# A change to a kernel

A Trainium2 kernel in raw Bass. Each change is traced through the code before it is run; then its result is given, and at the end why.

## The inputs

The reference program's inputs, by name, type and shape:

~~~text
L0_attn_data: float32 [8, 256, 512]
L0_attn_weight: float32 [512, 512]
L0_attn_mask: int32 [512, 512]
L0_ffn_W: float32 [512, 512]
L0_ffn_bias: float32 [512]
L0_ffn_A: float32 [16, 16, 512]
L0_ffn_Bf: float32 [16, 512, 16]
L0_ffn_coeffs: float32 [16]
L0_ffn_scales: float32 [16]
L1_attn_Wq_down: float32 [512, 64]
L1_attn_Wq_up: float32 [64, 512]
L1_attn_Wq_rope: float32 [512, 8192]
L1_attn_Wkv_down: float32 [512, 64]
L1_attn_Wk_up: float32 [64, 512]
L1_attn_Wv_up: float32 [64, 512]
L1_attn_Wk_rope: float32 [512, 64]
L1_attn_Wo: float32 [512, 512]
L1_ffn_w_gate_up: float32 [2752, 512]
L1_ffn_w_down: float32 [512, 1376]
~~~

## The kernel

This version passes the check below. Parts that the changes do not touch are left out, as marked.

~~~python
import concourse.bass as bass
from concourse import mybir
from contextlib import ExitStack
F32 = mybir.dt.float32
F32R = mybir.dt.float32r
I32 = mybir.dt.int32
ALU = mybir.AluOpType
ACT = mybir.ActivationFunctionType
AXX = mybir.AxisListType.X
P = 128
TOK, D = 2048, 512
NT = TOK // P
G = 4
GT = NT // G
GW = GT * P
DC = D // P
S = 256
# ... lines 18 to 20 left out
NI = -(-I_FF // P)
PW = 3 * D // 2
CW = 3 * D
L0_AT = 8 * CW
H = 128
HD, ROPE = 4, 64
# ... lines 27 to 29 left out
EX = 3 * HD
# ... lines 31 to 33 left out
def split_products(nc, out, hi_w, lo_w, hi_x, lo_x, first, last):
    nc.tensor.matmul(out, hi_w, hi_x, start=first, stop=False)
    nc.tensor.matmul(out, lo_w, hi_x, start=False, stop=False)
    return nc.tensor.matmul(out, hi_w, lo_x, start=False, stop=last)
def build(nc, x, wT, mwT, maskT, a_er, b_er, coef, scal, bias, ffw, wdown, wqu, wku, wvu, wrope, wo, out):
    ctx = ExitStack()
    with ctx:
        def sem(name):
            return ctx.enter_context(nc.semaphore(name))
        def sbuf(stack, name, shape, dt):
            return stack.enter_context(nc.sbuf_tensor(name, shape, dt))
        x_mid = nc.dram_tensor("x_mid", (NT, P, D), F32).ap()
        exq = nc.dram_tensor("exq", (H, EX, TOK), F32).ap()
        exk = nc.dram_tensor("exk", (H, EX, TOK), F32).ap()
        att = nc.dram_tensor("att", (H, HD + 1, TOK), F32).ap()
        psum = ctx.enter_context(nc.psum_tensor("psum", [P, 8 * 512], F32))
        def bank(n):
            return psum[:, 512 * n:512 * n + 512]
# ... lines 52 to 60 left out
        WH = sbuf(set_a, "WH", [P, NI * CW], F32R)
        WL = sbuf(set_a, "WL", [P, NI * CW], F32R)
# ... lines 63 to 77 left out
        XTH = sbuf(set_a, "XTH", [P, DC, GW], F32R)
        XTL = sbuf(set_a, "XTL", [P, DC, GW], F32R)
        HH = sbuf(set_a, "HH", [P, 2, GW], F32R)
        HL = sbuf(set_a, "HL", [P, 2, GW], F32R)
        XN = sbuf(set_a, "XN", [P, 2, D], F32)
        RAW = sbuf(set_a, "RAW", [P, 2, CW // 2], F32)
        spread = sbuf(set_a, "spread", [P, DC, P], F32)
        SG = sbuf(set_a, "SG", [P, GW], F32)
        HF = sbuf(set_a, "HF", [P, GW], F32)
        set_a.close()
        set_b = ExitStack()
        XAH = sbuf(set_b, "XAH", [P, DC, TOK], F32R)
        XAL = sbuf(set_b, "XAL", [P, DC, TOK], F32R)
        K1 = sbuf(set_b, "K1", [P, 2, TOK], F32R)
        K2 = sbuf(set_b, "K2", [P, TOK], F32R)
        X1 = sbuf(set_b, "X1", [P, G, 2, GW], F32R)
        X2 = sbuf(set_b, "X2", [P, G, 2, GW], F32R)
        WRH = sbuf(set_b, "WRH", [P, 2, DC * P], F32R)
        WRL = sbuf(set_b, "WRL", [P, 2, DC * P], F32R)
        NM = sbuf(set_b, "NM", [8, 2, P], F32R)
        PB = sbuf(set_b, "PB", [P, 2, 4 * 512], F32)
        WRAW = sbuf(set_b, "WRAW", [P, 2, DC * P], F32)
        VST = sbuf(set_b, "VST", [P, NT, 2, 32], F32)
        VA = sbuf(set_b, "VA", [P, NT, D], F32)
# ... lines 102 to 112 stand in the diff
        b_el = X1[:, 2:4, :, :].rearrange("p a b n -> p (a b) n")
        set_b.close()
        x_loaded, setup_loaded, setup_done = sem("x_loaded"), sem("setup_loaded"), sem("setup_done")
        wts = dict((n, sem(n)) for n in ("w_ready", "b_ready", "cnt_ready", "cnt_sum", "keep_ready", "upd_done",
                                         "weff_done", "mw_done", "wh_done", "bias_bc", "ident0", "ident_done",
                                         "consts_done"))
        def half(W, n):
            return W[:, L0_AT + n * DC * D:L0_AT + (n + 1) * DC * D]
        with nc.Block() as block:
            @block.sync
            def _(sp):
                for dst, src in ((s_coef[:, :], coef), (s_scal[:, :], scal), (s_b[:, :, :], b_er),
                                 (s_a[:, :, :], a_er), (s_wT[:, :], wT), (s_bias[:, :], bias),
                                 (s_mask[:, :], maskT), (s_mw[:, :], mwT)):
                    sp.dma_start(dst, src).then_inc(setup_loaded, 16)
                for g in range(G):
                    sp.dma_start(X[:, GT * g:GT * (g + 1), :],
                                 x[GT * g:GT * (g + 1)].rearrange("t p d -> p t d")).then_inc(x_loaded, 16)
            @block.gpsimd
            def _(pool):
                nc.gpsimd.memset(ident[:, :], 0.0).then_inc(wts["ident0"], 1)
                pool.wait_ge(wts["ident0"], 1)
                nc.gpsimd.affine_select(out=ident[:, :], in_=ident[:, :], compare_op=ALU.not_equal, fill=1.0, base=0,
                                        pattern=[[-1, P]], channel_multiplier=1).then_inc(wts["ident_done"], 1)
            @block.vector
            def _(dve):
# ... lines 139 to 144 left out
                nc.vector.tensor_tensor(s_coef[:, :], s_coef[:, :], s_scal[:, :], ALU.mult).then_inc(wts["w_ready"], 1)
                dve.wait_ge(wts["w_ready"], 1)
                for k in range(2):
                    nc.vector.tensor_scalar(s_b[:, k, :], s_b[:, k, :], s_coef[:, k:k + 1], None,
                                            ALU.mult).then_inc(wts["b_ready"], 1)
# ... lines 150 to 152 left out
                nc.vector.tensor_scalar(bias_half[:, :], bank(5), 0.5, None, ALU.mult).then_inc(setup_done, 1)
# ... lines 154 to 158 left out
                nc.vector.tensor_tensor(m3, m3, s_keep[:, :].unsqueeze(2).broadcast_to([P, DC * D // MB, MB]),
                                        ALU.mult).then_inc(wts["mw_done"], 1)
# ... lines 161 to 165 left out
                nc.vector.tensor_tensor(half(WL, 1), s_mw[:, :], half(WH, 1), ALU.subtract).then_inc(setup_done, 1)
                dve.wait_ge(wts["wh_done"], 2)
                nc.vector.tensor_tensor(half(WL, 0), s_wT[:, :], half(WH, 0), ALU.subtract).then_inc(setup_done, 1)
            @block.scalar
            def _(act):
                act.wait_ge(wts["mw_done"], 1)
                nc.scalar.copy(half(WH, 1), s_mw[:, :]).then_inc(wts["wh_done"], 1)
                act.wait_ge(wts["weff_done"], DC)
                nc.scalar.copy(half(WH, 0), s_wT[:, :]).then_inc(wts["wh_done"], 1)
            @block.tensor
            def _(pe):
                pe.wait_ge(setup_loaded, 8 * 16)
                pe.wait_ge(wts["consts_done"], 2 + P // MB)
                nc.tensor.matmul(bank(5), s_ones[:, :], s_bias[:, :], start=True, stop=True).then_inc(wts["bias_bc"], 1)
                pe.wait_ge(wts["cnt_ready"], 1)
                nc.tensor.matmul(bank(4)[:, 0:DC * D // MB], s_bd[:, :], s_cnt[:, :], start=True,
                                 stop=True).then_inc(wts["cnt_sum"], 1)
                pe.wait_ge(wts["b_ready"], 2)
                for c in range(DC):
                    for k in range(2):
                        last = nc.tensor.matmul(bank(c), s_a[:, k, P * c:P * (c + 1)], s_b[:, k, :], start=(k == 0),
                                                stop=(k == 1))
                    last.then_inc(wts["upd_done"], 1)
# ... lines 189 to 195 left out
        def moments(dve, s, n, srcs):
            for t in range(GT):
                nc.vector.bn_stats(stat[:, t, :], srcs[t]).then_inc(s["stat_step"], 1)
            dve.wait_ge(s["stat_step"], n * (2 * GT) + GT)
            dve.sem_inc(s["waited"], 1)
            for t in range(GT):
                nc.vector.bn_aggr(mv[:, t, :], stat[:, t, :]).then_inc(s["stat_step"], 1)
            dve.wait_ge(s["stat_step"], n * (2 * GT) + 2 * GT)
            nc.vector.tensor_scalar(veps[:, :], mv[:, :, 1], EPS, None, ALU.add).then_inc(s["var"], 1)
        def offsets(dve, s, n):
            dve.wait_ge(s["rstd"], n + 1)
            nc.vector.scalar_tensor_tensor(out=nbias[:, :], in0=mv[:, :, 0], scalar=-1.0, in1=rstd[:, :],
                                           op0=ALU.mult, op1=ALU.mult).then_inc(s["stats"], 1)
        def inverse_root(pool, s, n):
            pool.wait_ge(s["var"], n + 1)
            if n > 0:
                pool.wait_ge(s["normed"], GT * n)
            nc.gpsimd.tensor_tensor(rstd[:, :], veps[:, :], minus_half[:, :], ALU.pow).then_inc(s["rstd"], 1)
        def normalise(act, s, n, group, t, src, dst, wait_slot):
            act.wait_ge(s["stats"], group + 1)
            if wait_slot:
                act.wait_ge(s["transposed"], n - 1)
            nc.scalar.activation(dst, src, ACT.Identity, bias=nbias[:, t:t + 1],
                                 scale=rstd[:, t:t + 1]).then_inc(s["normed"], 1)
        def transpose(pe, s, n, t, src, wait_bank):
            pe.wait_ge(s["normed"], n + 1)
            if wait_bank is not None:
                pe.wait_ge(s["low"], wait_bank)
            for c in range(DC):
                last = nc.tensor.transpose(tp_bank(t)[:, P * c:P * (c + 1)], src[:, P * c:P * (c + 1)], ident[:, :])
            last.then_inc(s["transposed"], 1)
        def chunks(ap):
            return ap.rearrange("p (c n) -> p c n", c=DC)
        def high_half(act, s, n, t, dst):
            act.wait_ge(s["transposed"], n + 1)
            nc.scalar.copy(dst, chunks(tp_bank(t))).then_inc(s["high"], 1)
        def low_half(dve, s, m, t, dst, high):
            dve.wait_ge(s["high"], m + 1)
            nc.vector.tensor_tensor(dst, chunks(tp_bank(t)), high, ALU.subtract).then_inc(s["low"], 1)
# ... lines 235 to 238 left out
        def linear_pe(pe, s, m, w):
            def product(t):
# ... lines 241 to 243 left out
                for c in range(DC):
                    wh, wl = (half(W, w)[:, D * c:D * (c + 1)] for W in (WH, WL))
                    last = split_products(nc, bank(t), XTH[:, c, P * t:P * (t + 1)], XTL[:, c, P * t:P * (t + 1)], wh,
# ... lines 247 to 280 left out
        def gate_up(pe, s, m, g, i):
# ... lines 282 to 286 left out
            for k in range(2):
                for c in range(DC):
                    a = i * CW + k * D + c * P
                    last = split_products(nc, bank(4 + 2 * (i % 2) + k), WH[:, a:a + P], WL[:, a:a + P], XTH[:, c, :],
                                          XTL[:, c, :], c == 0, c == DC - 1)
            last.then_inc(s["gate_up"], 1)
        def down(pe, s, m, g, i, wait_banks):
# ... lines 294 to 297 left out
            for t in range(GT):
                hh, hl = (W[:, i % 2, P * t:P * (t + 1)] for W in (HH, HL))
                last = split_products(nc, bank(t), hh, hl, WH[:, a:a + D], WL[:, a:a + D], i == 0, i == NI - 1)
# ... lines 301 to 335 left out
        def ffn_dve(dve, s, m, g, ln, n, T, T_next, ahead, prior):
            for i in range(NI):
# ... lines 338 to 350 left out
                nc.vector.tensor_tensor(HL[:, i % 2, :], HF[:, :], HH[:, i % 2, :],
                                        ALU.subtract).then_inc(s["hidden_low"], 1)
            order = [("low", 0), ("low", 1), ("res", 0), ("res", 1), ("res", 2), ("low", 2), ("low", 3), ("res", 3)]
            for what, t in order:
                if what == "low" and ahead:
                    low_half(dve, s, m + (t + 4), t, xt(XTL, t), xt(XTH, t))
                elif what == "res":
                    dve.wait_ge(s["products"], m + (t + 1))
# ... lines 359 to 361 left out
        def load_pieces(sp, s, todo, raw_in):
            for n, (src, _, width, _) in enumerate(todo):
                if n >= 2:
                    sp.wait_ge(s["raw_read"], n - 1)
                sp.dma_start(RAW[:, n % 2, 0:width], src).then_inc(raw_in[n % 2], 16)
        def split_piece(pool, s, raw_in, n, piece):
            _, a, width, chunk = piece
            raw = RAW[:, n % 2, 0:width]
            pool.wait_ge(raw_in[n % 2], 16 * (n // 2 + 1))
            nc.gpsimd.tensor_scalar(WH[:, a:a + width], raw, 1.0, 1.0, ALU.mult, ALU.mult).then_inc(s["raw_high"], 1)
            pool.wait_ge(s["raw_high"], n + 1)
            nc.gpsimd.tensor_tensor(WL[:, a:a + width], raw, WH[:, a:a + width], ALU.subtract).then_inc(s["raw_read"], 1)
# ... lines 374 to 379 left out
        LAYERS = (0, 1, 0)
        FF0 = len(LAYERS) * NT
        LG = len(LAYERS) * G
        with nc.Block() as block:
            @block.sync
            def _(sp):
                load_pieces(sp, sa, todo, raw_in)
                for g in range(G):
                    sp.wait_ge(sa["residual"], FF0 + GT * (g + 1))
                    sp.dma_start(x_mid[GT * g:GT * (g + 1)].rearrange("t p d -> p t d"),
                                 X[:, GT * g:GT * (g + 1), :]).then_inc(sa["stored"], 16)
                sp.wait_ge(sa["stored"], 16 * G)
            @block.gpsimd
            def _(pool):
                inverse_root(pool, sa, 0)
                for n in range(LG):
                    inverse_root(pool, sa, n + 1)
                    if n * CW < L0_AT:
                        for k in (2 * n, 2 * n + 1):
                            split_piece(pool, sa, raw_in, k, todo[k])
                pool.wait_ge(sa["products"], FF0)
                for k in range(2 * L0_AT // CW, len(todo)):
                    split_piece(pool, sa, raw_in, k, todo[k])
                for n in range(LG + 1, LG + G):
                    inverse_root(pool, sa, n)
            @block.tensor
            def _(pe):
                for t in range(GT):
                    transpose(pe, sa, t, t, XN[:, t % 2, :], None)
                for layer, w in enumerate(LAYERS):
                    m0 = layer * NT
                    if layer == 0:
                        linear_pe(pe, sa, 0, w)
                    with pe.Fori(int(layer == 0), G) as g:
                        linear_pe(pe, sa, g * GT + m0, w)
                with pe.Fori(0, G - 1) as g:
                    ffn_pe(pe, sa, g * GT + FF0, g, g * GT + (FF0 + GT), True)
                ffn_pe(pe, sa, FF0 + NT - GT, G - 1, 0, False)
            @block.scalar
            def _(act):
                for t in range(GT):
                    normalise(act, sa, t, 0, t, X[:, t, :], XN[:, t % 2, :], t >= 2)
                    high_half(act, sa, t, t, xt(XTH, t))
                for layer, w in enumerate(LAYERS):
                    m0 = layer * NT
                    with act.Fori(0, G) as g:
                        linear_act(act, sa, g * GT + m0, g + G * layer, (g + 1) % G * GT)
                with act.Fori(0, G - 1) as g:
                    ffn_act(act, sa, g * GT + FF0, g, g * GT + (FF0 + GT), g + (LG + 1), g * GT + GT, True)
                ffn_act(act, sa, FF0 + NT - GT, G - 1, 0, 0, 0, False)
            @block.vector
            def _(dve):
# ... lines 432 to 440 left out
                for layer, w in enumerate(LAYERS):
                    m0, last = layer * NT, layer == len(LAYERS) - 1
                    bias_at = None if w else (layer // 2) * NT
                    with dve.Fori(0, G - int(last)) as g:
                        linear_dve(dve, sa, g * GT + m0, g + G * layer, g * GT, (g + 2) % G * GT,
                                   None if bias_at is None else g * GT + bias_at)
                    if last:
                        linear_dve(dve, sa, m0 + NT - GT, G * layer + G - 1, NT - GT, None, bias_at + NT - GT)
                with dve.Fori(0, G - 1) as g:
                    ffn_dve(dve, sa, g * GT + FF0, g, g * GT + (FF0 + GT), g + (LG + 1), g * GT, g * GT + GT, True,
                            g * GT + (FF0 + 2 * GT - NT))
                ffn_dve(dve, sa, FF0 + NT - GT, G - 1, 0, 0, NT - GT, 0, False, 0)
        sb = dense_sems("b_")
        sp1 = dict((n, sem("p_" + n)) for n in ("w_loaded", "wd_high", "wd_low", "c_ps", "k_ps", "c_sb", "k_high",
                                                "k_low", "ex_ps", "ex_high", "ex_low", "v_copied"))
        x_in = [sem(f"x_in{n}") for n in range(2)]
        ex_stored = [sem(f"ex_stored{n}") for n in range(4)]
# ... lines 458 to 597 stand in the diff
        ex_in = [sem(f"m_ex_in{n}") for n in range(G)]
        row_in = [sem(f"m_row_in{n}") for n in range(2)]
        sums_out = [sem(f"m_sums_out{n}") for n in range(G)]
        TURN = 8
        TURNS = UNITS // TURN
        ST = (psum[:, 0:1024], psum[:, 1024:2048])
        MX = (bank(4), bank(5))
        QR = bank(6)
        AUX = bank(7)
        PVO, TR = AUX[:, 0:S], AUX[0:8, S:S + P]
        def active(i, k, lag):
# ... lines 609 to 611 left out
        def wait_unit(eng, s, i, k, lag, per, off):
            if active(i, k, lag):
                eng.wait_ge(s, count(i, k, lag, per, off))
        def wait_dma(eng, sems, i, k, lag, per):
            n = len(sems)
            if active(i, k, lag):
                eng.wait_ge(sems[(k - lag) % n], i * (TURN // n * per) + ((k - lag) // n + 1) * per)
# ... lines 619 to 630 left out
        def sync_step(sp, i, k):
            tg, pair = k % G, i * 2 + k // G
            if active(i, k, 0):
                if tg == 0 and more_pairs(i, k):
                    sp.wait_ge(m["wr_low"], i * 2 + (k // G + 1))
                    sp.dma_start(WRAW[:, (k // G + 1) % 2, :], wrope[bass.ds(i * 2 + (k // G + 1), 1)].rearrange(
                        "a p n -> p (a n)")).then_inc(m["wraw_loaded"], 16)
                wait_unit(sp, m["scores"], i, k, 4, 2, 2)
# ... lines 639 to 645 left out
            if active(i, k, 2):
                wait_unit(sp, m["neg_max"], i, k, 2, 1, 1)
# ... lines 648 to 650 left out
            if active(i, k, 4):
                wait_unit(sp, m["pv_out"], i, k, 4, 1, 1)
                p4, t4 = (i * 2 + (k - 4) // G), (k - 4) % G
                for j in range(4):
                    h, b = j // 2, j % 2
                    c0 = GW * t4 + S * b
                    sp.dma_start(att[bass.ds(p4 * 2 + h, 1), :, c0:c0 + S],
                                 OSB[32 * j:32 * j + HD + 1, k % G, :]).then_inc(sums_out[k % G], 16)
# ... lines 659 to 670 left out
        def split_rope(pool, i, k, w, n):
            pool.wait_ge(m["wraw_loaded"], (n + 1) * 16)
            if not isinstance(i, int) or TURN * i + k > 0:
                pool.wait_ge(m["q_ps"], count(i, k, 0, 1, 0))
            pool.sem_inc(m["waited"], 1)
            nc.gpsimd.tensor_scalar(WRH[:, w, :], WRAW[:, w, :], 1.0, 1.0, ALU.mult,
                                    ALU.mult).then_inc(m["wr_high"], 1)
            pool.wait_ge(m["wr_high"], n + 1)
            nc.gpsimd.tensor_tensor(WRL[:, w, :], WRAW[:, w, :], WRH[:, w, :], ALU.subtract).then_inc(m["wr_low"], 1)
        def pe_step(pe, i, k):
            tg, w = k % G, k // G
            def maxima(j):
# ... lines 683 to 686 left out
                for q in range(2):
                    last = nc.tensor.matmul(MX[j % 2][:, S * q:S * (q + 1)],
                                            X1[0:KM, t1, h, S * b + P * q:S * b + P * (q + 1)],
                                            K1[0:KM, h, GW * t1 + S * b:GW * t1 + S * (b + 1)], start=True, stop=True)
                last.then_inc(m["mx_ps"], 1)
            def queries(cs):
                for c in cs:
                    a = P * c
                    last = split_products(nc, QR, WRH[:, w, a:a + P], WRL[:, w, a:a + P],
# ... lines 696 to 718 left out
            if active(i, k, 3):
# ... lines 720 to 722 left out
                for h in range(2):
                    wait_unit(pe, m["exps"], i, k, 4, 2, h + 1)
                    for b in range(2):
                        for kt in range(2):
# ... lines 727 to 731 left out
                            last = nc.tensor.matmul(o, K2[:, ks], X2[:, t3, h, qs], start=False, stop=True)
                    last.then_inc(m["scores"], 1)
            if active(i, k, 4):
# ... lines 735 to 739 left out
                for kt in range(2):
                    for j in range(4):
                        h, b = j // 2, j % 2
                        last = nc.tensor.matmul(PVO[32 * j:32 * (j + 1), :], VST[:, GT * t4 + 2 * b + kt, h, :],
                                                PB[:, k % 2, 512 * j + S * kt:512 * j + S * (kt + 1)], start=(kt == 0),
                                                stop=(kt == 1))
                last.then_inc(m["pv"], 1)
        def act_step(act, i, k):
# ... lines 748 to 752 left out
            if active(i, k, 0):
# ... lines 754 to 756 left out
                nc.scalar.copy(X2[ROPE:P, tg, 0, :], QR[0:ROPE, :]).then_inc(m["q_high1"], 1)
                nc.scalar.copy(X1[0:ROPE, tg, 1, :], QR[ROPE:P, :])
                nc.scalar.copy(X2[ROPE:P, tg, 1, :], QR[ROPE:P, :]).then_inc(m["q_high"], 1)
# ... lines 760 to 765 left out
        def dve_step(dve, i, k):
# ... lines 767 to 774 left out
            if active(i, k, 0):
                wait_unit(dve, m["q_high1"], i, k, 0, 1, 1)
                nc.vector.tensor_tensor(X2[0:ROPE, tg, 0, :], QR[0:ROPE, :], X1[0:ROPE, tg, 0, :], ALU.subtract)
                wait_unit(dve, m["q_high"], i, k, 0, 1, 1)
                nc.vector.tensor_tensor(X2[0:ROPE, tg, 1, :], QR[ROPE:P, :], X2[ROPE:P, tg, 1, :],
                                        ALU.subtract).then_inc(m["q_low"], 1)
            if active(i, k, 4):
                wait_unit(dve, m["pv"], i, k, 4, 1, 1)
                wait_dma(dve, sums_out, i, k, 8, 64)
                nc.vector.tensor_copy(OSB[:, k % G, :], PVO).then_inc(m["pv_out"], 1)
        with nc.Block() as block:
# ... lines 786 to 812 stand in the diff
        wo_cols = [(0, PW), (PW, 2 * PW), (2 * PW, DC * D)]
        ctodo = [(wo[:, a:b], L0_AT + a, b - a, None) for a, b in wo_cols]
        NWO = len(ctodo)
        ctodo += [p for i in range(NI) for p in pieces(i)]
        NUM = (XN[:, 0, :], XN[:, 1, :], SG[:, :])
        DEN = (bias_half[:, :], HF[:, :])
        o = dict((n, sem("o_" + n)) for n in ("zeros", "spread", "recip", "factor", "quotient"))
        num_in = [sem(f"o_num_in{n}") for n in range(3)]
        den_in = [sem(f"o_den_in{n}") for n in range(2)]
        def ot(W, Z, g):
            return Z[:, :, :] if g % 2 == 0 else half(W, 1).rearrange("p (c n) -> p c n", c=DC)
        with nc.Block() as block:
            @block.sync
            def _(sp):
                load_pieces(sp, sc, ctodo, craw_in)
                for g in range(G):
                    sp.wait_ge(sc["residual"], NT + GT * (g + 1))
                    sp.dma_start(out[GT * g:GT * (g + 1)].rearrange("t p d -> p t d"),
                                 X[:, GT * g:GT * (g + 1), :]).then_inc(sc["stored"], 16)
                sp.wait_ge(sc["stored"], 16 * G)
            @block.gpsimd
            def _(pool):
                nc.gpsimd.memset(spread[:, :, :], 0.0).then_inc(o["zeros"], 1)
                pool.wait_ge(o["zeros"], 1)
                for c in range(DC):
                    v = spread[:, c, :].rearrange("p (h d) -> p h d", d=HD)
                    nc.gpsimd.affine_select(out=v, in_=v, compare_op=ALU.not_equal, fill=1.0, base=-c * P // HD,
                                            pattern=[[-1, P // HD], [0, HD]],
                                            channel_multiplier=1).then_inc(o["spread"], 1)
                for k, piece in enumerate(ctodo):
                    if k == NWO + 12:
                        inverse_root(pool, sc, 0)
                    if k == NWO + 2 * L0_AT // CW:
                        pool.wait_ge(sc["products"], NT)
                    split_piece(pool, sc, craw_in, k, piece)
                for n in range(1, G):
                    inverse_root(pool, sc, n)
            @block.tensor
            def _(pe):
                def factors(g):
                    pe.wait_ge(o["recip"], g + 1)
                    for c in range(DC):
                        n = DC * g + c
                        if n >= GT:
                            pe.wait_ge(o["quotient"], n - GT + 1)
                        nc.tensor.matmul(bank(4 + c), spread[:, c, :], DEN[g % 2], start=True,
                                         stop=True).then_inc(o["factor"], 1)
                pe.wait_ge(o["spread"], DC)
                factors(0)
                pe.wait_ge(sc["raw_read"], NWO)
# ... lines 863 to 873 stand in the diff
                                                  c == DC - 1)
                        last.then_inc(sc["products"], 1)
                for t in range(GT):
                    transpose(pe, sc, t, t, XN[:, t % 2, :], None)
                with pe.Fori(0, G - 1) as g:
                    ffn_pe(pe, sc, g * GT + NT, g, g * GT + GT, True)
                ffn_pe(pe, sc, 2 * NT - GT, G - 1, 0, False)
            @block.scalar
            def _(act):
                def load_den(g):
                    if g >= 2:
                        act.wait_ge(o["factor"], DC * (g - 1))
                    act.dma_start(DEN[g % 2], att[:, HD, GW * g:GW * (g + 1)]).then_inc(den_in[g % 2], 16)
                def load_num(n):
                    g, c = n // DC, n % DC
                    if n >= 3:
                        act.wait_ge(sc["low"], n - 2)
                    act.dma_start(NUM[n % 3], att[32 * c:32 * (c + 1), 0:HD, GW * g:GW * (g + 1)]
                                  ).then_inc(num_in[n % 3], 16)
# ... lines 893 to 896 left out
                for g in range(G):
                    act.dma_start(X[:, GT * g:GT * (g + 1), :], x_mid[GT * g:GT * (g + 1)].rearrange("t p d -> p t d")
                                  ).then_inc(sc["loaded"], 16)
                for n in range(G * DC):
# ... lines 901 to 903 left out
                    act.wait_ge(o["quotient"], n + 1)
                    if g >= 2:
                        act.wait_ge(sc["products"], GT * (g - 1))
                    nc.scalar.copy(ot(WH, XTH, g)[:, c, :], NUM[n % 3]).then_inc(sc["high"], 1)
                    if 1 <= n and n + 2 < G * DC:
                        load_num(n + 2)
                for t in range(GT):
                    normalise(act, sc, t, 0, t, X[:, t, :], XN[:, t % 2, :], t >= 2)
                    high_half(act, sc, t, t, xt(XTH, t))
                with act.Fori(0, G - 1) as g:
                    ffn_act(act, sc, g * GT + NT, g, g * GT + GT, g + 1, g * GT + GT, True)
                ffn_act(act, sc, 2 * NT - GT, G - 1, 0, 0, 0, False)
            @block.vector
            def _(dve):
                def invert(g):
                    dve.wait_ge(den_in[g % 2], 16 * (g // 2 + 1))
                    nc.vector.reciprocal(DEN[g % 2], DEN[g % 2]).then_inc(o["recip"], 1)
# ... lines 921 to 937 stand in the diff
                        add_projection(g - 1, c)
                add_projection(G - 1, 0)
                add_projection(G - 1, 1)
                dve.wait_ge(sc["residual"], GT)
                moments(dve, sc, 0, [X[:, t, :] for t in range(GT)])
                offsets(dve, sc, 0)
                add_projection(G - 1, 2)
                add_projection(G - 1, 3)
                for t in range(GT):
                    low_half(dve, sc, NT + t, t, xt(XTL, t), xt(XTH, t))
                with dve.Fori(0, G - 1) as g:
                    ffn_dve(dve, sc, g * GT + NT, g, g * GT + GT, g + 1, g * GT, g * GT + GT, True, g * GT + 2 * GT)
                ffn_dve(dve, sc, 2 * NT - GT, G - 1, 0, 0, NT - GT, 0, False, 0)
_ORDER = ("x", "wT", "mwT", "maskT", "a_er", "b_er", "coef", "scal", "bias", "ffw", "wdown", "wqu", "wku", "wvu",
          "wrope", "wo")
def kernel(**inputs):
# ... lines 954 to 958 left out
    def rows(w):
# ... lines 960 to 998 left out
~~~

## The check

Each version is built for the chip and then run in the instruction-level simulator with its race detector on. The run must end, and the outputs must be finite and agree with the reference within bounds. A version can fail by a data race, a semaphore race, a deadlock, NaN or inf, wrong values, a read of memory that it has not written, or a refusal by the build. The simulator fills memory that was never written with NaN and refuses most reads of bytes that still belong to an earlier tile.

## Change 1, to the kernel above

~~~diff
--- before.py
+++ after.py
@@ -102,11 +102,11 @@
         OSB = sbuf(set_b, "OSB", [P, G, S], F32)
         WUP = sbuf(set_b, "WUP", [P, 2, D], F32)
         MXS = sbuf(set_b, "MXS", [P, 2, 8], F32)
+        b_xn = sbuf(set_b, "b_xn", [P, 2, D], F32)
+        b_wdh = sbuf(set_b, "b_wdh", [P, DC, 2 * P], F32R)
+        b_wdl = sbuf(set_b, "b_wdl", [P, DC, 2 * P], F32R)
         b_x = PB[:, :, :].rearrange("p a (t d) -> p a t d", t=GT)
-        b_xn = WRAW
         b_wd = VST[:, :, :, :].rearrange("p a b c -> p (a b c)")
-        b_wdh = WRH[:, :, :].rearrange("p a (b n) -> p (a b) n", n=2 * P)
-        b_wdl = WRL[:, :, :].rearrange("p a (b n) -> p (a b) n", n=2 * P)
         b_c = OSB[:, 0:2, :].rearrange("p a b -> p (a b)")
         b_kt = X2[:, 0, 0, :]
         b_eh = X1[:, 0:2, :, :].rearrange("p a b n -> p (a b) n")
@@ -458,140 +458,136 @@
         NEX = 2 * DC
         NOUT = NEX + GT
         NSLOT = 4
+        def all_stored(eng):
+            for n in range(NSLOT):
+                eng.wait_ge(ex_stored[n], 16 * 3 * NEX * G // NSLOT)
         def ex_bank(n):
             return bank((2 + n) % 4)
-        with nc.Block() as block:
-            @block.gpsimd
-            def _(pool):
-                for g in range(G):
-                    inverse_root(pool, sb, g)
-            @block.sync
-            def _(sp):
-                def load_x(g):
-                    if g >= 2:
-                        sp.wait_ge(sb["normed"], GT * (g - 1))
-                    sp.dma_start(b_x[:, g % 2, :, :], x_mid[GT * g:GT * (g + 1)].rearrange("t p d -> p t d")
-                                 ).then_inc(x_in[g % 2], 16)
-                load_x(0)
-                for dst, src in ((b_wd, wdown), (WUP[0:ROPE, 0, :], wqu), (WUP[ROPE:P, 0, :], wku),
-                                 (WUP[ROPE:P, 1, :], wvu)):
-                    sp.dma_start(dst, src).then_inc(sp1["w_loaded"], 16)
-                load_x(1)
-                for g in range(G):
-                    if g + 2 < G:
-                        load_x(g + 2)
-                    for n in range(NEX):
-                        c, eh, el = n % DC, b_eh[:, n % NSLOT, :], b_el[:, n % NSLOT, :]
-                        ex, rows = (exq, ((0, eh), (1, eh), (2, el))) if n < DC else (exk, ((0, eh), (2, eh), (1, el)))
-                        for r, src in rows:
-                            sp.wait_ge(sp1["ex_high" if src is eh else "ex_low"], NEX * g + n + 1)
-                            sp.dma_start(ex[32 * c:32 * (c + 1), HD * r:HD * (r + 1), GW * g:GW * (g + 1)],
-                                         src.bitcast(F32)).then_inc(ex_stored[n % NSLOT], 16)
-                for n in range(NSLOT):
-                    sp.wait_ge(ex_stored[n], 16 * 3 * NEX * G // NSLOT)
-            @block.vector
-            def _(dve):
-                def x_moments(g):
-                    dve.wait_ge(x_in[g % 2], 16 * (g // 2 + 1))
-                    moments(dve, sb, g, [b_x[:, g % 2, t, :] for t in range(GT)])
-                def x_low(n):
-                    low_half(dve, sb, n, n % GT, XAL[:, :, P * n:P * (n + 1)], XAH[:, :, P * n:P * (n + 1)])
-                x_moments(0)
-                offsets(dve, sb, 0)
-                dve.wait_ge(sp1["wd_high"], 1)
-                nc.vector.tensor_tensor(b_wdl, b_wd.rearrange("p (c n) -> p c n", c=DC), b_wdh,
-                                        ALU.subtract).then_inc(sp1["wd_low"], 1)
-                x_moments(1)
-                for n in range(GT):
-                    x_low(n)
-                for g in range(G):
-                    dve.wait_ge(sp1["k_high"], g + 1)
-                    nc.vector.tensor_tensor(K2[ROPE:P, GW * g:GW * (g + 1)], bank(1)[ROPE:P, :], b_kt[ROPE:P, :],
-                                            ALU.subtract).then_inc(sp1["k_low"], 1)
+        def project_pool(pool):
+            for g in range(G):
+                inverse_root(pool, sb, g)
+        def project_sync(sp):
+            def load_x(g):
+                if g >= 2:
+                    sp.wait_ge(sb["normed"], GT * (g - 1))
+                sp.dma_start(b_x[:, g % 2, :, :], x_mid[GT * g:GT * (g + 1)].rearrange("t p d -> p t d")
+                             ).then_inc(x_in[g % 2], 16)
+            load_x(0)
+            for dst, src in ((b_wd, wdown), (WUP[0:ROPE, 0, :], wqu), (WUP[ROPE:P, 0, :], wku),
+                             (WUP[ROPE:P, 1, :], wvu)):
+                sp.dma_start(dst, src).then_inc(sp1["w_loaded"], 16)
+            load_x(1)
+            for g in range(G):
+                if g + 2 < G:
+                    load_x(g + 2)
+                for n in range(NEX):
+                    c, eh, el = n % DC, b_eh[:, n % NSLOT, :], b_el[:, n % NSLOT, :]
+                    ex, rows = (exq, ((0, eh), (1, eh), (2, el))) if n < DC else (exk, ((0, eh), (2, eh), (1, el)))
+                    for r, src in rows:
+                        sp.wait_ge(sp1["ex_high" if src is eh else "ex_low"], NEX * g + n + 1)
+                        sp.dma_start(ex[32 * c:32 * (c + 1), HD * r:HD * (r + 1), GW * g:GW * (g + 1)],
+                                     src.bitcast(F32)).then_inc(ex_stored[n % NSLOT], 16)
+            all_stored(sp)
+        def project_dve(dve):
+            def x_moments(g):
+                dve.wait_ge(x_in[g % 2], 16 * (g // 2 + 1))
+                moments(dve, sb, g, [b_x[:, g % 2, t, :] for t in range(GT)])
+            def x_low(n):
+                low_half(dve, sb, n, n % GT, XAL[:, :, P * n:P * (n + 1)], XAH[:, :, P * n:P * (n + 1)])
+            x_moments(0)
+            offsets(dve, sb, 0)
+            dve.wait_ge(sp1["wd_high"], 1)
+            nc.vector.tensor_tensor(b_wdl[:, :, :], b_wd.rearrange("p (c n) -> p c n", c=DC), b_wdh[:, :, :],
+                                    ALU.subtract).then_inc(sp1["wd_low"], 1)
+            x_moments(1)
+            for n in range(GT):
+                x_low(n)
+            for g in range(G):
+                dve.wait_ge(sp1["k_high"], g + 1)
+                nc.vector.tensor_tensor(K2[ROPE:P, GW * g:GW * (g + 1)], bank(1)[ROPE:P, :], b_kt[ROPE:P, :],
+                                        ALU.subtract).then_inc(sp1["k_low"], 1)
+                if g + 1 < G:
+                    dve.wait_ge(sb["normed"], GT * (g + 1))
+                    offsets(dve, sb, g + 1)
+                for n in range(NEX):
+                    k = NEX * g + n
+                    dve.wait_ge(sp1["ex_high"], k + 1)
+                    if k >= NSLOT:
+                        dve.wait_ge(ex_stored[n % NSLOT], 48 * (k // NSLOT))
+                    nc.vector.tensor_tensor(b_el[:, n % NSLOT, :], ex_bank(n), b_eh[:, n % NSLOT, :],
+                                            ALU.subtract).then_inc(sp1["ex_low"], 1)
+                    if n % 2 and g + 1 < G:
+                        x_low(GT * (g + 1) + n // 2)
+                if g + 2 < G:
+                    x_moments(g + 2)
+        def project_act(act):
+            def x_normalise(n):
+                normalise(act, sb, n, n // GT, n % GT, b_x[:, n // GT % 2, n % GT, :], b_xn[:, n % 2, :], n >= 2)
+            def x_high(n):
+                high_half(act, sb, n, n % GT, XAH[:, :, P * n:P * (n + 1)])
+            act.wait_ge(sp1["w_loaded"], 16 * 4)
+            nc.scalar.copy(b_wdh[:, :, :], b_wd.rearrange("p (c n) -> p c n", c=DC)).then_inc(sp1["wd_high"], 1)
+            for n in range(GT):
+                x_normalise(n)
+                x_high(n)
+            for g in range(G):
+                at = slice(GW * g, GW * (g + 1))
+                act.wait_ge(sp1["c_ps"], g + 1)
+                nc.scalar.copy(b_c, bank(0)).then_inc(sp1["c_sb"], 1)
+                act.wait_ge(sp1["k_ps"], g + 1)
+                if g > 0:
+                    act.wait_ge(sp1["k_low"], g)
+                nc.scalar.copy(b_kt[ROPE:P, :], bank(1)[ROPE:P, :])
+                nc.scalar.copy(K2[0:ROPE, at], bank(1)[0:ROPE, :])
+                nc.scalar.copy(K1[0:ROPE, 0, at], bank(1)[0:ROPE, :])
+                nc.scalar.copy(K1[0:ROPE, 1, at], bank(1)[0:ROPE, :]).then_inc(sp1["k_high"], 1)
+                for n in range(NEX):
+                    k = NEX * g + n
+                    act.wait_ge(sp1["ex_ps"], NOUT * g + n + 1)
+                    if k >= NSLOT:
+                        act.wait_ge(ex_stored[n % NSLOT], 48 * (k // NSLOT))
+                    nc.scalar.copy(b_eh[:, n % NSLOT, :], ex_bank(n)).then_inc(sp1["ex_high"], 1)
                     if g + 1 < G:
-                        dve.wait_ge(sb["normed"], GT * (g + 1))
-                        offsets(dve, sb, g + 1)
-                    for n in range(NEX):
-                        k = NEX * g + n
-                        dve.wait_ge(sp1["ex_high"], k + 1)
-                        if k >= NSLOT:
-                            dve.wait_ge(ex_stored[n % NSLOT], 48 * (k // NSLOT))
-                        nc.vector.tensor_tensor(b_el[:, n % NSLOT, :], ex_bank(n), b_eh[:, n % NSLOT, :],
-                                                ALU.subtract).then_inc(sp1["ex_low"], 1)
-                        if n % 2 and g + 1 < G:
-                            x_low(GT * (g + 1) + n // 2)
-                    if g + 2 < G:
-                        x_moments(g + 2)
-            @block.scalar
-            def _(act):
-                def x_normalise(n):
-                    normalise(act, sb, n, n // GT, n % GT, b_x[:, n // GT % 2, n % GT, :], b_xn[:, n % 2, :], n >= 2)
-                def x_high(n):
-                    high_half(act, sb, n, n % GT, XAH[:, :, P * n:P * (n + 1)])
-                act.wait_ge(sp1["w_loaded"], 16 * 4)
-                nc.scalar.copy(b_wdh, b_wd.rearrange("p (c n) -> p c n", c=DC)).then_inc(sp1["wd_high"], 1)
-                for n in range(GT):
-                    x_normalise(n)
-                    x_high(n)
-                for g in range(G):
-                    at = slice(GW * g, GW * (g + 1))
-                    act.wait_ge(sp1["c_ps"], g + 1)
-                    nc.scalar.copy(b_c, bank(0)).then_inc(sp1["c_sb"], 1)
-                    act.wait_ge(sp1["k_ps"], g + 1)
-                    if g > 0:
-                        act.wait_ge(sp1["k_low"], g)
-                    nc.scalar.copy(b_kt[ROPE:P, :], bank(1)[ROPE:P, :])
-                    nc.scalar.copy(K2[0:ROPE, at], bank(1)[0:ROPE, :])
-                    nc.scalar.copy(K1[0:ROPE, 0, at], bank(1)[0:ROPE, :])
-                    nc.scalar.copy(K1[0:ROPE, 1, at], bank(1)[0:ROPE, :]).then_inc(sp1["k_high"], 1)
-                    for n in range(NEX):
-                        k = NEX * g + n
-                        act.wait_ge(sp1["ex_ps"], NOUT * g + n + 1)
-                        if k >= NSLOT:
-                            act.wait_ge(ex_stored[n % NSLOT], 48 * (k // NSLOT))
-                        nc.scalar.copy(b_eh[:, n % NSLOT, :], ex_bank(n)).then_inc(sp1["ex_high"], 1)
-                        if g + 1 < G:
-                            if n % 2:
-                                x_high(GT * (g + 1) + n // 2)
-                            else:
-                                x_normalise(GT * (g + 1) + n // 2)
-                    for t in range(GT):
-                        act.wait_ge(sp1["ex_ps"], NOUT * g + NEX + t + 1)
-                        nc.scalar.copy(VA[:, GT * g + t, :], ex_bank(NEX + t)).then_inc(sp1["v_copied"], 1)
-            @block.tensor
-            def _(pe):
-                def x_transpose(n):
-                    transpose(pe, sb, n, n % GT, b_xn[:, n % 2, :], n - 3 if n >= GT else None)
-                for n in range(GT):
-                    x_transpose(n)
-                for g in range(G):
-                    at = slice(GW * g, GW * (g + 1))
-                    pe.wait_ge(sb["low"], GT * (g + 1))
-                    pe.wait_ge(sp1["wd_low"], 1)
-                    if g > 0:
-                        pe.wait_ge(sp1["v_copied"], GT * g)
-                    for k, signal in ((0, "c_ps"), (1, "k_ps")):
-                        for c in range(DC):
-                            last = split_products(nc, bank(k), b_wdh[:, c, P * k:P * (k + 1)],
-                                                  b_wdl[:, c, P * k:P * (k + 1)], XAH[:, c, at], XAL[:, c, at],
-                                                  c == 0, c == DC - 1)
-                        last.then_inc(sp1[signal], 1)
-                    pe.wait_ge(sp1["c_sb"], g + 1)
-                    for n in range(NOUT):
-                        if n == 2:
-                            pe.wait_ge(sp1["k_low"], g + 1)
-                        if n >= NSLOT:
-                            pe.wait_ge(sp1["ex_low"], NEX * g + n - NSLOT + 1)
-                        c = n % DC
-                        if n < DC:
-                            w, r = WUP[0:ROPE, 0, P * c:P * (c + 1)], b_c[0:ROPE, :]
-                        elif n < NEX:
-                            w, r = WUP[ROPE:P, 0, P * c:P * (c + 1)], b_c[ROPE:P, :]
+                        if n % 2:
+                            x_high(GT * (g + 1) + n // 2)
                         else:
-                            w, r = b_c[ROPE:P, P * (n - NEX):P * (n - NEX + 1)], WUP[ROPE:P, 1, :]
-                        nc.tensor.matmul(ex_bank(n), w, r, start=True, stop=True).then_inc(sp1["ex_ps"], 1)
-                        if n % 2 and n < NEX and g + 1 < G:
-                            x_transpose(GT * (g + 1) + n // 2)
+                            x_normalise(GT * (g + 1) + n // 2)
+                for t in range(GT):
+                    act.wait_ge(sp1["ex_ps"], NOUT * g + NEX + t + 1)
+                    nc.scalar.copy(VA[:, GT * g + t, :], ex_bank(NEX + t)).then_inc(sp1["v_copied"], 1)
+        def project_pe(pe):
+            def x_transpose(n):
+                transpose(pe, sb, n, n % GT, b_xn[:, n % 2, :], n - 3 if n >= GT else None)
+            for n in range(GT):
+                x_transpose(n)
+            for g in range(G):
+                at = slice(GW * g, GW * (g + 1))
+                pe.wait_ge(sb["low"], GT * (g + 1))
+                pe.wait_ge(sp1["wd_low"], 1)
+                if g > 0:
+                    pe.wait_ge(sp1["v_copied"], GT * g)
+                for k, signal in ((0, "c_ps"), (1, "k_ps")):
+                    for c in range(DC):
+                        last = split_products(nc, bank(k), b_wdh[:, c, P * k:P * (k + 1)],
+                                              b_wdl[:, c, P * k:P * (k + 1)], XAH[:, c, at], XAL[:, c, at],
+                                              c == 0, c == DC - 1)
+                    last.then_inc(sp1[signal], 1)
+                pe.wait_ge(sp1["c_sb"], g + 1)
+                for n in range(NOUT):
+                    if n == 2:
+                        pe.wait_ge(sp1["k_low"], g + 1)
+                    if n >= NSLOT:
+                        pe.wait_ge(sp1["ex_low"], NEX * g + n - NSLOT + 1)
+                    c = n % DC
+                    if n < DC:
+                        w, r = WUP[0:ROPE, 0, P * c:P * (c + 1)], b_c[0:ROPE, :]
+                    elif n < NEX:
+                        w, r = WUP[ROPE:P, 0, P * c:P * (c + 1)], b_c[ROPE:P, :]
+                    else:
+                        w, r = b_c[ROPE:P, P * (n - NEX):P * (n - NEX + 1)], WUP[ROPE:P, 1, :]
+                    nc.tensor.matmul(ex_bank(n), w, r, start=True, stop=True).then_inc(sp1["ex_ps"], 1)
+                    if n % 2 and n < NEX and g + 1 < G:
+                        x_transpose(GT * (g + 1) + n // 2)
         m = dict((n, sem("m_" + n)) for n in (
             "ones", "vst_init", "wraw_loaded", "wr_high", "wr_low", "q_ps", "q_high1", "q_high", "q_low", "mx_ps", "maxed", "max_t",
             "neg_max", "waited", "scores", "exps", "vst", "pv", "pv_out"))
@@ -786,27 +782,38 @@
             @block.sync
             def _(sp):
                 sp.dma_start(WRAW[:, 0, :], wrope[0]).then_inc(m["wraw_loaded"], 16)
+                project_sync(sp)
                 sp.wait_ge(m["ones"], 1)
                 steps(sp, sync_step)
                 for n in range(G):
                     sp.wait_ge(sums_out[n], 64 * UNITS // G)
             @block.gpsimd
             def _(pool):
+                split_rope(pool, 0, 0, 0, 0)
+                project_pool(pool)
+                pool.wait_ge(sp1["wd_low"], 1)
                 nc.gpsimd.memset(VST[:, :, :, :], 0.0).then_inc(m["vst_init"], 1)
                 pool.wait_ge(m["vst_init"], 1)
                 nc.gpsimd.memset(VST[:, :, :, HD:HD + 1], 1.0).then_inc(m["vst_init"], 1)
                 pool.wait_ge(m["vst_init"], 2)
-                split_rope(pool, 0, 0, 0, 0)
+                pool.wait_ge(sp1["v_copied"], NT)
                 steps(pool, pool_step)
             @block.vector
             def _(dve):
                 nc.vector.memset(K1[ROPE:96, :, :].bitcast(F32), 1.0).then_inc(m["ones"], 1)
+                project_dve(dve)
                 steps(dve, dve_step)
             @block.scalar
             def _(act):
+                project_act(act)
+                all_stored(act)
                 steps(act, act_step)
             @block.tensor
             def _(pe):
+                project_pe(pe)
+                pe.wait_ge(sp1["v_copied"], NT)
+                pe.wait_ge(sp1["ex_low"], NEX * G)
+                pe.wait_ge(sb["low"], NT)
                 steps(pe, pe_step)
         sc = dense_sems("c_")
         craw_in = [sem(f"c_raw_in{n}") for n in range(2)]
@@ -863,11 +870,12 @@
                 for g in range(G):
                     if g + 1 < G:
                         factors(g + 1)
-                    pe.wait_ge(sc["low"], DC * (g + 1))
                     for t in range(GT):
                         if g > 0:
                             pe.wait_ge(sc["residual"], GT * (g - 1) + t + 1)
                         for c in range(DC):
+                            if t == 0:
+                                pe.wait_ge(sc["low"], DC * g + c + 1)
                             wh, wl = (half(W, 0)[:, D * c:D * (c + 1)] for W in (WH, WL))
                             last = split_products(nc, bank(t), ot(WH, XTH, g)[:, c, P * t:P * (t + 1)],
                                                   ot(WL, XTL, g)[:, c, P * t:P * (t + 1)], wh, wl, c == 0,
@@ -921,17 +929,27 @@
                 def add_projection(g, t):
                     dve.wait_ge(sc["products"], GT * g + t + 1)
                     residual(sc, t, GT * g, 1.0, sc["residual"])
+                def divide(n):
+                    dve.wait_ge(o["factor"], n + 1)
+                    dve.wait_ge(num_in[n % 3], 16 * (n // 3 + 1))
+                    nc.vector.tensor_tensor(NUM[n % 3], NUM[n % 3], bank(4 + n % DC),
+                                            ALU.mult).then_inc(o["quotient"], 1)
+                def quotient_low(n):
+                    g, c = n // DC, n % DC
+                    dve.wait_ge(sc["high"], n + 1)
+                    if g >= 2:
+                        dve.wait_ge(sc["products"], GT * (g - 1))
+                    nc.vector.tensor_tensor(ot(WL, XTL, g)[:, c, :], NUM[n % 3], ot(WH, XTH, g)[:, c, :],
+                                            ALU.subtract).then_inc(sc["low"], 1)
                 invert(0)
+                divide(0)
                 for n in range(G * DC):
                     g, c = n // DC, n % DC
-                    if c == 0 and g + 1 < G:
+                    if n + 1 < G * DC:
+                        divide(n + 1)
+                    quotient_low(n)
+                    if c == 1 and g + 1 < G:
                         invert(g + 1)
-                    dve.wait_ge(o["factor"], n + 1)
-                    dve.wait_ge(num_in[n % 3], 16 * (n // 3 + 1))
-                    nc.vector.tensor_tensor(NUM[n % 3], NUM[n % 3], bank(4 + c), ALU.mult).then_inc(o["quotient"], 1)
-                    dve.wait_ge(sc["high"], n + 1)
-                    nc.vector.tensor_tensor(ot(WL, XTL, g)[:, c, :], NUM[n % 3], ot(WH, XTH, g)[:, c, :],
-                                            ALU.subtract).then_inc(sc["low"], 1)
                     if n == DC:
                         dve.wait_ge(sc["loaded"], 16 * G)
                     if g > 0:
~~~

### Trace

1. The diff in order.
 - Allocations: `b_xn`, `b_wdh` and `b_wdl` become tensors of their own; they aliased `WRAW`, `WRH` and `WRL`.
 - `all_stored` is factored out. The projection block becomes five functions, `project_*`, with unchanged bodies apart from `[:, :, :]` on the new tensors.
 - Attention block: each engine runs its projection first. The block boundary goes, and waits on `wd_low`, `v_copied`, `ex_low`, `low` and `ex_stored` come in. `split_rope(0, 0, 0, 0)` moves to the front of the pool queue.
 - Output block, PE: the `sc["low"]` wait is split per `c` at `t == 0`.
 - Output block, DVE: `divide(n + 1)` now precedes `quotient_low(n)`, and `invert(g + 1)` moves from `c == 0` to `c == 1`.

2. Does set_b still fit? Bytes per partition:
 - `XAH`, `XAL`, `VA`: 3 x 32768 = 98304.
 - `K1`, `X1`, `X2`, `PB`: 4 x 16384 = 65536.
 - `K2`: 8192.
 - `WRH`, `WRL`, `WRAW`, `VST`, `OSB`, `WUP`: 6 x 4096 = 24576.
 - `NM` 1024, `MXS` 64.
 The old sum is 197696; adding 3 x 4096 gives 209984. The Trainium skill gives about 208 KiB usable, so about 2,800 bytes remain for tensors outside both sets. `ident` takes 512 and the small statistics about 200. The declarations of the rest are left out, so the full total cannot be formed; no overflow is shown.

3. Removing the block boundary removes its ordering, so each alias needs a line. `VST` is `b_wd`. It is read by ACT (`wd_high`) and by DVE, which waits `wd_high` and raises `wd_low`. The pool memset now follows `pool.wait_ge(sp1["wd_low"], 1)`, so both reads are finished. The pool's copies from `VA` come after `v_copied` reaches NT = 16, its final value of G * GT. Closed.

4. `X1` is `b_eh`/`b_el`, sources of stores to DRAM. Can attention overwrite a slot still being stored? Each of the 4 slots receives 8 * 4 / 4 = 8 uses of 3 DMAs, 24 x 16 = 384, which is what `16 * 3 * NEX * G // NSLOT` gives. SP waits for that at the end of `project_sync`, and ACT waits in `all_stored(act)` before `steps`. ACT writes `X1[0:ROPE, ...]` only afterwards, and any SP load of `exq`/`exk` follows in SP order. DVE's read of `b_eh` ends before `ex_low`, which gates the last store of each slot. The full multiple of 16 is awaited, which the Trainium skill requires for landed data.

5. `X2[:, 0, 0, :]` is `b_kt`. ACT writes rows 64 to 127 and DVE reads them for `k_low`. At `n == 2` with g = 3 PE waits `k_low` >= 4, and ACT's first `X2` write waits for query results that PE computes later. `OSB[:, 0:2]` is `b_c`, read by PE. DVE overwrites `OSB` only after `pv`, which a later PE matmul raises; the skill says matmuls start and complete in program order. No gap is visible.

6. `PB` is `b_x`. It is read by DVE's `bn_stats` and ACT's normalise. Exponentials land in it after `scores`, hence after PE's `sb["low"]` >= NT. On DVE `x_moments(3)` ends iteration g = 1, ahead of the last `x_low` in g = 2, and `moments` waits on `stat_step`. ACT's normalise of n = 15 precedes its transpose and `low` 16. Ordered by `pe.wait_ge(sb["low"], NT)`.

7. PSUM. `ST` covers banks 0 to 3, `MX` banks 4 and 5, `QR` bank 6, `AUX` bank 7. The projection used bank 0 (ACT read, `c_sb`), bank 1 (ACT then DVE, `k_low`), and `ex_bank` = banks (2+n)%4 (ACT and DVE, `ex_low` 32; V reads, `v_copied` 16). Transposes go through `tp_bank`, whose definition is left out; all its reads end by `low` 16. The three PE waits, with `c_sb` and `k_low` already met, cover every reader.

8. `split_rope` at the head of the pool queue: it waits `wraw_loaded` 16, whose DMA SP issues first, and writes `WRH`/`WRL`. Would this clobber `b_wdh` or `b_xn`? They no longer alias. The `q_ps` wait is skipped for (0, 0), and no earlier reader of `WRH` exists in this block.

9. The `K1[ROPE:96]` memset touches partitions 64 to 95; ACT writes 0 to 63, so they are disjoint. SP keeps `m["ones"]` >= 1 before `steps`. K rows written by ACT precede `k_high`, then `k_low`, then PE.

10. Is there a cycle in the merged block? Pool runs all four `inverse_root` calls before waiting `wd_low`; these need only `var` and `normed`. DVE needs `rstd` 1 for `offsets`, served first after `split_rope`. SP's projection waits on ACT and DVE only. No projection engine waits for attention work, so the queues drain in turn.

11. Output block, first trips. DVE: `invert(0)`, `divide(0)`; n = 0: `divide(1)`, `quotient_low(0)`; n = 1: `divide(2)`, `quotient_low(1)`, `invert(1)`. PE gave factors 1 to 4 from `factors(0)`. `factors(1)` waits recip 2, met at n = 1, and quotients 1 to 4, the last from `divide(3)` at n = 2. At n = 3 `divide(4)` needs factor 5, which needs quotient 1. No cycle. `NUM`: ACT at n = 1 issues `load_num(3)`, waiting `low` 1, and `divide(3)` comes two trips later; slots 0 to 2 are evidently preloaded in the omitted lines.

12. Middle trip. At n = 7 `divide(8)` needs factor 9, so PE must pass group 0 (`low` 1 to 4) and recip 3, given at n = 5. `load_den(2)` waits factor 4; its call site is left out, but that value comes early. At n = 6 `add_projection(0, 2)` needs products 3, issued by PE before `factors(2)`, so `divide(7)` at n = 6 is not blocked. `quotient_low(8)` waits products 4, already issued.

13. Last trips. `invert(3)` is at n = 9, and `factors(3)` needs quotients 9 to 12, reached at n = 10. Group 2's products need residual 5 to 8, added at n = 8 to 11. n = 15 skips `divide`, and the tail adds group 3.

14. Overwrites there: bank `4 + c` is rewritten after quotient n - 3, meaning `divide(n - 4)` has read it. Slot (n+2)%3 is reloaded after `low` n, so `quotient_low(n - 1)` and ACT's copy are done. `quotient_low(n)` reads its own engine's product after `high` n + 1, which follows `quotient` n + 1. PE's split wait reads chunk c at `low` DC * g + c + 1, and later t need no more.

15. Weighing: no race, cycle or stale read follows from the printed lines. The riskiest new access is ACT's write to `X1` over slots being stored, closed by `all_stored(act)`; the bank reuse is closed by PE's three waits. The residual doubt is the SBUF margin of about 3 KB against unprinted allocations. The version should pass.

Verdict before the run: it passes the check (chance of passing: 83 in 100).

### Result

The version passed the check.

## Why change 1 passed

A near version deadlocked:

~~~text
DeadlockException: Deadlock detected!
simulate(): machine quiescent with 50 timeline(s) still parked — deadlock:
  core 0 I-3028: parked on SemWait { wait: SyncWait { sync_type: semaphore, id: 147, ant_name: Some("b_normed"), wait_mode: sem_ge_imm, wait_value: Some(4), wait_reg: None }, receive_overhead_ns: 0 }
  core 0 I-3739: parked on SemWait { wait: SyncWait { sync_type: semaphore, id: 170, ant_name: Some("p_wd_low"), wait_mode: sem_ge_imm, wait_value: Some(1), wait_reg: None }, receive_overhead_ns: 35 }
[cut]
~~~

From that version to this one:

~~~diff
--- before.py
+++ after.py
@@ -791,9 +791,9 @@
             def _(pool):
                 split_rope(pool, 0, 0, 0, 0)
+                project_pool(pool)
                 pool.wait_ge(sp1["wd_low"], 1)
                 nc.gpsimd.memset(VST[:, :, :, :], 0.0).then_inc(m["vst_init"], 1)
                 pool.wait_ge(m["vst_init"], 1)
                 nc.gpsimd.memset(VST[:, :, :, HD:HD + 1], 1.0).then_inc(m["vst_init"], 1)
-                project_pool(pool)
                 pool.wait_ge(m["vst_init"], 2)
                 pool.wait_ge(sp1["v_copied"], NT)
~~~

The place most easily broken is the pool queue of the merged block. `pool.wait_ge(sp1["wd_low"], 1)` guards the memset of `VST`, which is also `b_wd`. `wd_low` comes from DVE, and in `project_dve` it follows `offsets(dve, sb, 0)`, which waits `rstd` 1. Only `inverse_root` on the pool raises `rstd`. So `project_pool(pool)` must stand before that wait, as it does here. Its own waits need only `var` and `normed`, which come from DVE and ACT without any later pool work.

The near version had the wait first and `project_pool` after the two memsets. The pool then waited for `wd_low`, DVE for `rstd`, and ACT's normalise for `stats`. The message shows `p_wd_low` >= 1 parked, likely the pool, since PE would stop earlier in its first transpose. It also shows `b_normed` >= 4 parked, likely SP in `load_x(2)`. The rule comes from the code: a queue runs its waits in order, so a signal that the awaited work needs must be issued ahead of the wait.

The other risks are also closed: `all_stored(act)` for `X1`, PE's three waits for the banks, and separate tensors for `b_xn`, `b_wdh` and `b_wdl`.

The trace in hindsight. The forecast was right. Step 10 decided it: the pool runs all four `inverse_root` calls "before waiting `wd_low`". Step 15 named `X1` as the riskiest access, whereas the near version broke at the order in step 10.

Step 11 is false where, after ACT's load at n = 1, "`divide(3)` comes two trips later". Trip n calls `divide(n + 1)`, so `divide(3)` is in trip 2, one trip later, as the same step says earlier. Its order still holds. Step 12 argues that "`divide(7)` at n = 6 is not blocked" by `add_projection(0, 2)`, but in trip 6 `divide(n + 1)` stands before `add_projection(g - 1, c)`; the call ahead of it is `add_projection(0, 1)` in trip 5, whose products 2 PE also issues before `factors(2)`, so the conclusion holds. Step 1's "each engine runs its projection first" is loose: SP's `WRAW` load, the pool's `split_rope` and DVE's `K1` memset stand ahead of it.

Step 2's sizes for `ident` and the statistics were guesses, as were step 11's preloaded slots and step 6's writer of `PB`. The build settles the SBUF doubt of step 2, and the run settles the cycles of steps 10 to 13 in the simulator. A run on the chip: not run.

To carry over. When two blocks are merged into one, list for each wait moved onto a queue what its producer needs, and check that none of it is issued later on the same queue. Here the pool's `wd_low` wait had to follow `project_pool`, because DVE needs `rstd` before it raises `wd_low`.
